# A change to a kernel

A Trainium2 kernel in Tile. Each change is traced through the code before it is run; then its result is given, and at the end why.

## The inputs

The reference program's inputs, by name, type and shape:

~~~text
x: float32 [64, 256, 256]
adj: float32 [256, 256]
L0_gnn_W1: float32 [512, 256]
L0_gnn_b1: float32 [256]
L0_gnn_W2: float32 [256, 1]
L0_gnn_b2: float32 [1]
L0_gnn_Wa: float32 [256, 256]
L0_gnn_ba: float32 [256]
L0_gnn_Wm: float32 [256, 256]
L0_gnn_bm: float32 [256]
L0_gnn_beta1: float32 []
L0_gnn_beta2: float32 []
L0_gnn_beta3: float32 []
L1_gnn_W1: float32 [512, 256]
L1_gnn_b1: float32 [256]
L1_gnn_W2: float32 [256, 1]
L1_gnn_b2: float32 [1]
L1_gnn_Wa: float32 [256, 256]
L1_gnn_ba: float32 [256]
L1_gnn_Wm: float32 [256, 256]
L1_gnn_bm: float32 [256]
L1_gnn_beta1: float32 []
L1_gnn_beta2: float32 []
L1_gnn_beta3: float32 []
L2_gnn_W1: float32 [256, 256]
L2_gnn_W2: float32 [256]
L2_gnn_b2: float32 [1]
L2_gnn_bias2: float32 [256]
L3_gnn_W1: float32 [512, 256]
L3_gnn_b1: float32 [256]
L3_gnn_W2: float32 [256, 1]
L3_gnn_b2: float32 [1]
L3_gnn_Wa: float32 [256, 256]
L3_gnn_ba: float32 [256]
L3_gnn_Wm: float32 [256, 256]
L3_gnn_bm: float32 [256]
L3_gnn_beta1: float32 []
L3_gnn_beta2: float32 []
L3_gnn_beta3: float32 []
~~~

## The kernel

This version passes the check below. Parts that the changes do not touch are left out, as marked.

~~~python
from contextlib import ExitStack
import concourse.bass as bass
import concourse.tile as tile
from concourse import mybir
from concourse.masks import make_identity
from concourse._compat import with_exitstack
FP = mybir.dt.float32
I32 = mybir.dt.int32
AF = mybir.ActivationFunctionType
ALU = mybir.AluOpType
AX = mybir.AxisListType
P = 128
B, N, D = 64, 256, 256
GNN = ("L0_gnn_", "L1_gnn_", "L3_gnn_")
LAST = GNN[2]
LEFT = 64
REST, DIAGONAL, BLOCKS = 0, 1, 5
EARLY = slice(0, BLOCKS + 16)
LATE = slice(BLOCKS + 16, BLOCKS + 32)
REST_OF_IT = (99, 99)
FAST = [(k, 0, i) for k in range(2) for i in range(4)] + [(0, 1, 0), (0, 1, 1)]
FETCHED = [(1, 1, i) for i in range(4)] + [(0, 1, 2), (0, 1, 3)]
COPIES = {0: (4, 2, 1, 0), 1: (6, 2, 1, 0), 3: (8, 2, 0, 1)}
FETCH_U = (-1, 0, 1, 2, 3, 4, 5)
FETCH_AHEAD = 3
VEC = {}
for _l in GNN:
    for _n in ("b1", "W2", "ba", "bm"):
        VEC[_l + _n] = len(VEC)
VEC["L2_gnn_W2"] = len(VEC)
SCA = {}
for _l in GNN:
    for _n in ("b2", "beta1", "beta2", "beta3"):
        SCA[_l + _n] = len(SCA)
SCA["L2_gnn_b2"] = len(SCA)
def blk(c):
    return slice(c * P, (c + 1) * P)
def quarter(q):
    return slice(q * 64, (q + 1) * 64)
class Scratch:
    def __init__(self, t):
        self.t, self.used = t, 0
    def tile(self, shape, dtype, name):
        n = 1
        for x in shape[1:]:
            n *= x
        t = self.t[0 : shape[0], self.used : self.used + n]
        self.used += n
        return t if len(shape) == 2 else t.rearrange("p (x y) -> p x y", y=shape[2])
@with_exitstack
def adj_seq_kernel(ctx: ExitStack, tc: tile.TileContext, a: dict, out: bass.AP):
    nc = tc.nc
    mm = nc.tensor.matmul
    const = ctx.enter_context(tc.tile_pool(name="const", bufs=1))
    ident = const.tile([P, P], FP, name="ident")
    make_identity(nc, ident)
    adj = const.tile([P, 2, N], FP, name="adj")
    nc.sync.dma_start(out=adj, in_=a["adj"].rearrange("(c p) v -> p c v", p=P))
    vecs = const.tile([P, len(VEC), 2], FP, name="vecs")
    nc.scalar.dma_start(out=vecs, in_=a["vecs"])
    scas = const.tile([P, len(SCA)], FP, name="scas")
    nc.scalar.dma_start(out=scas, in_=a["scas"].partition_broadcast(P))
    def row(name, source):
        t = const.tile([P, D], FP, name=name)
        nc.scalar.dma_start(out=t, in_=source.partition_broadcast(P))
        return t
    def vec(name, c):
        return vecs[:, VEC[name], c : c + 1]
    def sca(name):
        return scas[:, SCA[name] : SCA[name] + 1]
    bias2 = row("bias2", a["L2_gnn_bias2"])
    w1, wa, wm, b1row, w2row, zbias = {}, {}, {}, {}, {}, {}
    for l in GNN:
        w1[l] = const.tile([P, 2, 2, D], FP, name=l + "w1")
# ... lines 75 to 80 left out
        for kept, n, beta in ((wm, "Wm", "beta3"), (wa, "Wa", "beta2")):
            kept[l] = const.tile([P, 2, D], FP, name=l + n)
            nc.sync.dma_start(out=kept[l], in_=a[l + n].rearrange("(c p) e -> p c e", p=P))
            nc.gpsimd.tensor_scalar(kept[l], kept[l], sca(l + beta), None, ALU.mult)
        zbias[l] = const.tile([P, 2], FP, name=l + "zbias")
        zb = const.tile([P, 2], FP, name=l + "zb")
# ... lines 87 to 92 left out
    for l in GNN:
        halfb2[l] = const.tile([P, 1], FP, name=l + "halfb2")
        nc.vector.tensor_scalar(halfb2[l], sca(l + "b2"), 0.5, None, ALU.mult)
    twob2 = const.tile([P, 1], FP, name="twob2")
    nc.vector.tensor_scalar(twob2, sca("L2_gnn_b2"), 2.0, None, ALU.mult)
    ones = const.tile([P, P], FP, name="ones")
    nc.gpsimd.memset(ones, 1.0)
    w2q = const.tile([P, 2, D + 1], FP, name="w2q")
    nc.sync.dma_start(out=w2q[:, :, 0:D], in_=a["L2_gnn_W1T"].rearrange("(c p) e -> p c e", p=P))
    qb = const.tile([P, 2, P], FP, name="qb")
    halves = (slice(0, 64), slice(64, P))
    def counts(pool, pc):
        mask = pool.tile([P, 2, N], FP, name="mask")
        nc.vector.tensor_scalar(mask, adj, 0.0, None, ALU.not_equal)
        nc.gpsimd.affine_select(
            out=mask, in_=mask, compare_op=ALU.not_equal, fill=0.0, base=0,
            pattern=[[P, 2], [-1, N]], channel_multiplier=1,
        )
        upto = pool.tile([P, 8, 64], FP, name="upto")
        flat = mask.rearrange("p m v -> p (m v)")
        nc.vector.tensor_tensor_scan(upto.rearrange("p s v -> p (s v)"), flat, flat, 0.0, ALU.add, ALU.bypass)
        past = pool.tile([P, 8], FP, name="past")
        nc.vector.memset(past, 0.0)
        nc.vector.tensor_copy(past[:, 1:8], upto[:, 0:7, 63])
        deg = pool.tile([P, 8], FP, name="deg")
        nc.vector.tensor_tensor(deg, upto[:, :, 63], past, ALU.subtract)
        lower = pool.tile([P, P], FP, name="lower")
        same = pool.tile([P, P], FP, name="same")
        other = pool.tile([P, P], FP, name="other")
        for t in (lower, same, other):
            nc.gpsimd.memset(t, 0.0)
        for h in halves:
            nc.gpsimd.affine_select(
                out=lower[h, h], in_=ones[h, h], compare_op=ALU.is_gt, fill=0.0, base=0,
                pattern=[[1, 64]], channel_multiplier=-1,
            )
            nc.gpsimd.tensor_copy(same[h, h], ones[h, h])
        nc.gpsimd.tensor_copy(other[0:1, 64:P], ones[0:1, 64:P])
        t = pc()
        mm(out=t[:, 0:8], lhsT=lower, rhs=deg, start=True, stop=True)
        mm(out=t[:, 8:16], lhsT=same, rhs=deg, start=True, stop=True)
        first = pool.tile([P, 8], FP, name="first")
        nc.vector.tensor_copy(first, t[:, 0:8])
        last = pool.tile([P, 8], FP, name="last")
        nc.vector.tensor_tensor(last, first, deg, ALU.add)
        over = pool.tile([P, 8], FP, name="over")
        nc.vector.tensor_scalar(over, t[:, 8:16], -128.0, 0.0, ALU.add, ALU.max)
        begin = pool.tile([P, 9], FP, name="begin")
        nc.vector.memset(begin, 0.0)
        nc.vector.tensor_tensor_scan(begin[:, 1:9], over, over, 0.0, ALU.add, ALU.bypass)
        t = pc()
        mm(out=t[:, 0:1], lhsT=other, rhs=begin[:, 8:9], start=True, stop=True)
        nc.vector.tensor_scalar(begin, begin, t[:, 0:1], None, ALU.add)
        number = pool.tile([P, 8, 64], FP, name="number")
        shift = pool.tile([P, 8], FP, name="shift")
        nc.vector.tensor_tensor(shift, first, past, ALU.subtract)
        nc.vector.tensor_tensor(number, upto, shift.unsqueeze(2).to_broadcast([P, 8, 64]), ALU.add)
        nc.vector.tensor_tensor(number, number, mask.rearrange("p m (s v) -> p (m s) v", v=64), ALU.mult)
        return first, last, begin, number
    many = const.tile([1, 1], I32, name="many")
    with tc.tile_pool(name="pc", bufs=2, space=bass.MemoryType.PSUM) as pc, tc.tile_pool(name="cnt", bufs=1) as cnt:
        begin = counts(cnt, lambda: pc.tile([P, 16], FP, tag="pc", name="pc"))[2]
        end = pc.tile([1, 1], FP, name="end")
        mm(out=end, lhsT=ident[:, P - 1 : P], rhs=begin[:, 8:9], start=True, stop=True)
        nc.vector.tensor_scalar(many, end, float(LEFT), None, ALU.is_gt)
        bmrow = cnt.tile([P, D], FP, name="bmrow")
        nc.scalar.dma_start(out=bmrow, in_=a["rows"][VEC[LAST + "bm"]].partition_broadcast(P))
        nc.vector.tensor_scalar(zbrow, zbrow, sca(LAST + "beta2"), None, ALU.mult)
        nc.vector.scalar_tensor_tensor(zbrow, bmrow, sca(LAST + "beta3"), zbrow, ALU.mult, ALU.add)
        w2n = cnt.tile([P, 2, D], FP, name="w2n")
        nc.sync.dma_start(out=w2n, in_=a["L2_gnn_W1"].rearrange("(c p) e -> p c e", p=P))
        t = pc.tile([P, 2], FP, name="qt")
        for m in range(2):
            for c in range(2):
                mm(out=t[:, m : m + 1], lhsT=w2n[:, c, blk(m)], rhs=vec("L2_gnn_W2", c), start=c == 0, stop=c == 1)
        nc.vector.tensor_copy(w2q[:, :, D], t)
        for c in range(2):
            nc.vector.tensor_scalar(qb[:, c, :], ones, w2q[:, c, D : D + 1], None, ALU.mult)
    too_many = nc.values_load(
        many, min_val=0, max_val=1, skip_runtime_bounds_check_because="a comparison's result is 0 or 1"
    )
    def open_pools(stack):
        pool = lambda name, bufs, **k: stack.enter_context(tc.tile_pool(name=name, bufs=bufs, **k))
        k = dict(fm=pool("fm", 2), wk=pool("wk", 2), one=pool("one", 1))
        k["ps"] = pool("ps", 5, space=bass.MemoryType.PSUM)
        k["ga"] = pool("ga", 3, space=bass.MemoryType.PSUM)
        return k
    def stages(pools):
        fm, wk, one, ps, ga = (pools[k] for k in ("fm", "wk", "one", "ps", "ga"))
        def psum():
            return ps.tile([P, 2, 256], FP, tag="ps", name="ps")
        def product(o, lhs, rhs):
            for m in range(2):
                for c in range(2):
                    mm(out=o[:, m, :], lhsT=lhs[:, c, blk(m)], rhs=rhs[:, c, :], start=c == 0, stop=c == 1)
        def flip(o, src):
            for m in range(2):
                for c in range(2):
                    nc.tensor.transpose(o[:, m, blk(c)], src[:, c, blk(m)], ident)
        def hT_tile(st):
            return one.tile([P, 2, 2, N], FP, tag="hT" + st["side"], name="hT")
        def h_tile(st, g):
            return fm.tile([P, 2, D], FP, tag=f"h{g}" + st["side"], name=f"h{g}")
        def load(st):
            st["h"] = []
            st["hT"] = hT_tile(st)
            for g in range(2):
                h = h_tile(st, g)
                b = st["b"] + g
                nc.sync.dma_start(out=h, in_=a["x"][bass.ds(b, 1)].rearrange("b (c p) d -> p (b c) d", p=P))
                nc.sync.dma_start(
                    out=st["hT"][:, :, g, :], in_=a["xT"][bass.ds(b, 1)].rearrange("b (c p) n -> p (b c) n", p=P)
                )
                st["h"].append(h)
        def mixed(st, l):
            mT = one.tile([P, 2, 2, N], FP, tag="mT" + st["side"], name="mT")
            for g in range(2):
                t = psum()
                product(t, st["h"][g], adj)
                nc.vector.tensor_tensor(mT[:, :, g, :], t, st["hT"][:, :, g, :], ALU.mult)
                yield 0
            st["mT"] = mT
        def kept(st, l):
            hb = one.tile([P, 2, 2, N], FP, tag="hb", name="hb")
            for i in range(2):
                if l == LAST:
                    for m in range(2):
                        nc.vector.scalar_tensor_tensor(
                            hb[:, i, m, :], st["h"][i][:, m, :], sca(l + "beta1"), zbrow, ALU.mult, ALU.add
                        )
                else:
                    nc.scalar.activation(
                        hb[:, i], st["hT"][:, i], AF.Identity, bias=zbias[l][:, i : i + 1], scale=sca(l + "beta1")
                    )
            return hb
        def finish(st, l):
            sa, mT = st["sa"], st["mT"]
            few_scores = l == GNN[1]
            hb = kept(st, l)
            aT = one.tile([P, 2, 2, N], FP, tag="aT", name="aT")
            for g in range(2):
                t = psum()
                product(t, st["h"][g], sa[:, :, g, :])
                nc.scalar.copy(aT[:, :, g, :], t)
                yield g if few_scores else 1
            if l == LAST:
                for g in range(2):
                    z = psum()
                    for m in range(2):
                        for j, (w, y) in enumerate(((wm[l], mT), (wa[l], aT))):
                            for c in range(2):
                                mm(out=z[:, m, :], lhsT=y[:, c, g, blk(m)], rhs=w[:, c, :],
                                   start=j == 0 and c == 0, stop=j == 1 and c == 1)
                        yield m * (1 + g)
                    o = h_tile(st, g)
                    nc.vector.tensor_tensor(o, hb[:, g], z, ALU.add)
                    nc.sync.dma_start(
                        out=out[bass.ds(st["b"] + g, 1)].rearrange("b (c p) d -> p (b c) d", p=P), in_=o
                    )
                return
            hT = hT_tile(st)
            for m in range(2):
                z = psum()
                for j, (w, y) in enumerate(((wm[l], mT), (wa[l], aT))):
                    for c in range(2):
                        mm(out=z, lhsT=w[:, c, blk(m)], rhs=y[:, c], start=j == 0 and c == 0, stop=j == 1 and c == 1)
                    if j == 0:
                        yield 0
                nc.vector.tensor_tensor(hT[:, m], hb[:, m], z, ALU.add)
                yield m if few_scores else 1 + m
            st["hT"] = hT
            st["h"] = []
            for g in range(2):
                t = psum()
                flip(t, hT[:, :, g, :])
                h = h_tile(st, g)
                nc.scalar.copy(h, t)
                st["h"].append(h)
                yield 0 if few_scores else (1, 1)
        def attention(st):
            hT = st["hT"]
            f, e, eT = [], [], []
            hb = one.tile([P, 2, 2, N], FP, tag="hb", name="hb")
            logits = one.tile([P, 2, 2, N], FP, tag="mT" + st["side"], name="logits")
            own = one.tile([P, 2, 2], FP, tag="own_f", name="own_f")
            rows = psum()
            for c in range(2):
                mm(out=rows, lhsT=qb[:, c, :], rhs=hT[:, c], start=c == 0, stop=c == 1)
            for g in range(2):
                f.append(one.tile([P, 2, D + 2], FP, tag=f"f{g}", name=f"f{g}"))
                nc.gpsimd.memset(f[g][:, :, D + 1 : D + 2], 1.0)
                e.append(one.tile([P, 2, N], FP, tag=f"e{g}", name=f"e{g}"))
                for m in range(2):
                    t = psum().rearrange("p a b -> p (a b)")
                    for c in range(2):
                        mm(out=t[:, 0 : D + 1], lhsT=hT[:, c, g, blk(m)], rhs=w2q[:, c, :], start=c == 0, stop=c == 1)
                    nc.vector.tensor_scalar(own[:, g, m : m + 1], t[:, D : D + 1], twob2, None, ALU.add)
                    nc.scalar.copy(f[g][:, m, 0 : D + 1], t[:, 0 : D + 1])
                    nc.gpsimd.tensor_tensor(hb[:, g, m, :], st["h"][g][:, m, :], bias2, ALU.add)
                    yield 0
                for m in range(2):
                    nc.scalar.activation(
                        logits[:, g, m, :], rows[:, g, :], AF.Identity, bias=own[:, g, m : m + 1]
                    )
            for g in range(2):
                top = one.tile([P, 2], FP, tag=f"top{g}", name="top")
                nc.vector.scalar_tensor_tensor(e[g], logits[:, g], 0.01, logits[:, g], ALU.mult, ALU.max)
                for m in range(2):
                    nc.vector.tensor_tensor_reduce(
# ... lines 302 to 304 left out
                for m in range(2):
                    nc.scalar.activation(
                        e[g][:, m, :], logits[:, g, m, :], AF.Exp, bias=top[:, m : m + 1], scale=-1.0
                    )
                yield 1 + 2 * g
            st["h"], st["hT"] = [], hT_tile(st)
            def flip_h(g):
                t = psum()
                flip(t, st["h"][g])
                nc.scalar.copy(st["hT"][:, :, g, :], t)
            st["flip"] = flip_h
            for g in range(2):
                t = psum()
                flip(t, e[g])
                eT.append(logits[:, g])
                nc.scalar.copy(eT[g], t)
                yield 1
                h = h_tile(st, g)
                for m in range(2):
                    t = psum().rearrange("p a b -> p (a b)")
                    for c in range(2):
                        mm(out=t[:, 0 : D + 2], lhsT=eT[g][:, c, blk(m)], rhs=f[g][:, c, :], start=c == 0, stop=c == 1)
                    r = one.tile([P, 1], FP, tag="r", name="r")
                    nc.vector.reciprocal(r, t[:, D + 1 : D + 2])
                    nc.vector.scalar_tensor_tensor(h[:, m, :], t[:, 0:D], r, hb[:, g, m, :], ALU.mult, ALU.add)
                    if (g, m) == (1, 0):
                        flip_h(0)
                    yield 0
                st["h"].append(h)
        return dict(psum=psum, product=product, load=load, mixed=mixed, finish=finish, attention=attention)
    def few(stack):
        pools = open_pools(stack)
        wk, one, ga = pools["wk"], pools["one"], pools["ga"]
        s = stages(pools)
        psum, mixed, finish, attention, load = (s[k] for k in ("psum", "mixed", "finish", "attention", "load"))
        pick = one.tile([P, 2, 8, P], FP, name="pick")
        gu = one.tile([P, 2, 8, 64], FP, name="gu")
        gva = one.tile([P, 2, 8, 64], FP, name="gva")
        picko = one.tile([P, 4, P], FP, name="picko")
        guo = one.tile([P, 2, P], FP, name="guo")
        gvo = one.tile([P, N], FP, name="gvo")
        ids_u = one.tile([P, len(FETCHED)], I32, name="ids_u")
        ids_v = one.tile([P, len(FETCHED)], I32, name="ids_v")
        left_u = one.tile([P, 1], I32, name="left_u")
        left_v = one.tile([P, 1], I32, name="left_v")
        tables = stack.enter_context(tc.tile_pool(name="tables", bufs=1, space=bass.MemoryType.DRAM))
        diag = one.tile([P, 2, N], FP, name="diag")
        nc.gpsimd.affine_select(
            out=diag, in_=adj, compare_op=ALU.is_equal, fill=0.0, base=0, pattern=[[P, 2], [-1, N]], channel_multiplier=1
        )
        nc.gpsimd.tensor_scalar(diag, diag, 0.5, None, ALU.mult)
        def edges():
            scratch = Scratch(one.tile([P, len(FAST) * 2 * D], FP, tag="preb", name="scratch"))
            flat = lambda: psum().rearrange("p a b -> p (a b)")
            first, last, begin, number = counts(scratch, flat)
            place = scratch.tile([P, P], FP, name="place")
            nc.gpsimd.iota(place, [[1, P]], base=0, channel_multiplier=0, allow_small_or_imprecise_dtypes=True)
            place1 = scratch.tile([P, P], FP, name="place1")
            nc.gpsimd.iota(place1, [[1, P]], base=1, channel_multiplier=0, allow_small_or_imprecise_dtypes=True)
            every = lambda t: t.unsqueeze(1).to_broadcast([P, 8, P])
            each = lambda t, n=P: t.unsqueeze(2).to_broadcast([P, 8, n])
            since = scratch.tile([P, 8, P], FP, name="since")
            until = scratch.tile([P, 8, P], FP, name="until")
            nc.vector.tensor_tensor(since, every(place), each(first), ALU.is_ge)
            nc.vector.tensor_tensor(until, every(place), each(last), ALU.is_lt)
            for k, h in enumerate(halves):
                nc.vector.tensor_tensor(pick[h, k], since[h], until[h], ALU.mult)
            for m in range(2):
                t = psum().rearrange("p a (b e) -> p (a b) e", e=P)
                ms = slice(4 * m, 4 * m + 4)
                for i in range(4):
                    for k, h in enumerate(halves):
                        mm(out=t[halves[1 - k], i, :], lhsT=number[h, 4 * m + i, :], rhs=pick[h, k, 4 * m + i, :],
                           start=True, stop=True)
                for k in range(2):
# ... lines 380 to 383 left out
            lo = scratch.tile([P, 8], FP, name="lo")
            hi = scratch.tile([P, 8], FP, name="hi")
# ... lines 386 to 399 left out
            over = scratch.tile([P, 8, 64], FP, name="over")
# ... lines 401 to 411 left out
            v0 = scratch.tile([P, 4], FP, name="v0")
            nc.gpsimd.iota(v0, [[64, 4]], base=0, channel_multiplier=0, allow_small_or_imprecise_dtypes=True)
            for k, h in enumerate(halves):
                for m in range(2):
# ... lines 416 to 427 left out
                    if here:
                        i, n = here[0][2], len(here)
                        f = FETCHED.index(here[0])
                        for b, x, ids in ((P * m + 64 * k, gu[:, k, ms, :], ids_u), (None, gv, ids_v)):
# ... lines 432 to 435 left out
                            r = scratch.tile([P, 4], FP, name="r")
# ... lines 437 to 449 left out
            gv = scratch.tile([P, N], FP, name="gv")
            nc.scalar.copy(gv, t[:, 2:4, :].rearrange("p a b -> p (a b)"))
            nc.vector.scalar_tensor_tensor(gvo, gv, 0.5, w[:, 0:N], ALU.mult, ALU.mult)
            nodes, y = (since[:, 2 * i : 2 * i + 2, :].rearrange("p a b -> p (a b)") for i in (1, 2))
            nc.gpsimd.iota(nodes, [[1, N]], base=0, channel_multiplier=0, allow_small_or_imprecise_dtypes=True)
            for x, ids in ((guo.rearrange("p a b -> p (a b)"), left_u), (gv, left_v)):
                nc.vector.tensor_tensor(y, x, nodes, ALU.mult)
                r = scratch.tile([P, 1], FP, name="r")
                nc.vector.tensor_reduce(r, y, AX.X, ALU.add)
                for g, h in enumerate(halves):
                    nc.vector.tensor_scalar(ids[h], r[h], 2.0, float(g), ALU.mult, ALU.add)
        def before(st, l):
            hT = st["hT"]
            pu = one.tile([P, 2, 2, D], FP, tag="pu" + st["side"], name="pu")
            pv = one.tile([P, 2, 2, D], FP, tag="pv" + st["side"], name="pv")
            pre = one.tile([P, len(FAST), 2 * D], FP, tag="pre" + st["side"], name="pre")
            flat = lambda t: t.rearrange("p m g d -> p m (g d)")
            order = [(m, g) for m in range(2) for g in range(2)]
            if l == LAST:
                order = [(m, g) for g in range(2) for m in range(2)]
            st["tables"] = [
                tables.tile([N, 2 * D], FP, tag="table" + t + st["side"], name="table" + t) for t in "uv"
            ]
            st["pu"], st["pv"], st["pre"] = pu, pv, pre
            for m, g in order:
                if l == LAST and (m, g) == (1, 0):
                    st["flip"](1)
                t = psum()
                for c in range(2):
                    mm(out=t, lhsT=hT[:, c, g, blk(m)], rhs=w1[l][:, c], start=c == 0, stop=c == 1)
                nc.scalar.copy(pu[:, m, g, :], t[:, 0, :])
                nc.vector.tensor_tensor(pv[:, m, g, :], t[:, 1, :], b1row[l], ALU.add)
                if m == 0:
                    h = halves[0]
                    nc.scalar.copy(pre[h, 0:4, g * D : g * D + D], t[h, 0:1, :].to_broadcast([64, 4, D]))
                if g == 1 and m == 0:
                    for rows, x in zip(st["tables"], (pu, pv)):
                        nc.sync.dma_start(out=rows[blk(m)], in_=flat(x)[:, m])
                if g == 1:
                    rows_v(st, 2 * m, 2, 0)
                yield 1 - m if l != LAST else 0, 1
            for rows, x in zip(st["tables"], (pu, pv)):
                nc.sync.dma_start(out=rows[blk(1)], in_=flat(x)[:, 1])
            yield REST_OF_IT
            yield from mixed(st, l)
        def scores(st, l):
            pu, pv, pre = st["pu"], st["pv"], st["pre"]
            raw = wk.tile([P, LATE.stop], FP, tag="raw", name="raw")
            val = wk.tile([P, LATE.stop], FP, tag="val", name="val")
            rm = one.tile([P, 2, 8, 2, 64], FP, tag="rm", name="rm")
            ro = one.tile([P, N], FP, tag="ro", name="ro")
            st["val"], st["rm"], st["ro"] = val, rm, ro
            def rated(t, i):
                junk = wk.tile([P, D], FP, tag="junk", name="junk")
                nc.vector.scalar_tensor_tensor(
                    junk, t, 0.0, w2row[l], ALU.max, ALU.mult, accum_out=raw[:, i : i + 1]
                )
            def both(t, *cols):
                for g in range(2):
                    rated(t[:, g, :], cols[g])
            def scaled(o, x, i, n):
                nc.gpsimd.tensor_tensor(o, x, val[:, i : i + n].unsqueeze(2).to_broadcast(list(x.shape)), ALU.mult)
            own = one.tile([P, 2, 2, D], FP, tag="own", name="own")
            nc.gpsimd.tensor_tensor(own, pu, pv, ALU.add)
            left = one.tile([P, D], FP, tag="left", name="left")
            fetched = one.tile([P, len(FETCHED), 2, D], FP, tag="fetched", name="fetched")
            pick_of = lambda f: (
                (left, left_u, left_v) if f < 0 else
                (fetched[:, f].rearrange("p g d -> p (g d)"), ids_u[:, f : f + 1], ids_v[:, f : f + 1])
            )
            table_of = lambda t, f: t.rearrange("n (g d) -> (n g) d", g=2) if f < 0 else t
            fetches = []
            for n in range(len(FETCH_U) + FETCH_AHEAD):
                for f, t, op in ((n, 0, ALU.bypass), (n - FETCH_AHEAD, 1, ALU.add)):
                    if 0 <= f < len(FETCH_U):
                        f = FETCH_U[f]
                        to, *ids = pick_of(f)
                        fetches.append((to, table_of(st["tables"][t], f), ids[t], op))
            def fetch(n):
                for to, rows, ids, op in fetches[:n]:
                    nc.gpsimd.indirect_dma_start(
                        out=to, out_offset=None, in_=rows,
                        in_offset=bass.IndirectOffsetOnAxis(ap=ids, axis=0), compute_op=op,
                    )
                del fetches[:n]
            def tile_scores(t, k, m, i):
                col = BLOCKS + 16 * m + 4 * k + i
                both(t, col, col + 8)
            def rated_all(cols, m):
                nc.scalar.activation(val[:, cols], raw[:, cols], AF.Tanh, bias=halfb2[l], scale=0.5)
                nc.scalar.add(val[:, cols], val[:, cols], 1.0)
                if m == 0:
                    scaled(ro.unsqueeze(1), gvo.unsqueeze(1), REST, 1)
                for g in range(2):
                    for k in range(2):
                        ms = slice(4 * m, 4 * m + 4)
                        scaled(rm[:, k, ms, g, :], gva[:, k, ms, :], BLOCKS + 16 * m + 8 * g + 4 * k, 4)
            def made():
                for n, (k, m, i) in enumerate(FAST):
                    t = ga.tile([P, 2, D], FP, tag="ga", name="ga")
                    mm(out=t, lhsT=pick[:, k, 4 * m + i, :], rhs=pre[:, n], start=True, stop=True)
                    tile_scores(t, k, m, i)
                    fetch(2)
                    if n in COPIES:
                        f, tiles, k, m = COPIES[n]
                        rows_u(st, f, tiles, k, m)
                        rows_v(st, f, tiles, k)
                    if n in (2, 4):
                        both(own[:, n // 4], DIAGONAL + n - 2, DIAGONAL + n - 1)
                    if n == 7:
                        rated(left, REST)
                        rated_all(EARLY, 0)
                    yield
            def got():
                for f, block in enumerate(FETCHED):
                    tile_scores(fetched[:, f], *block)
                    if f == 4:
                        early(st)
                    yield
            return made(), got(), lambda: rated_all(LATE, 1)
        def rows_u(st, f, n, k, m):
            h = halves[k]
            nc.scalar.copy(
                st["pre"][h, f : f + n],
                st["pu"][h, m].rearrange("p g d -> p (g d)").unsqueeze(1).to_broadcast([64, n, 2 * D]),
            )
        def rows_v(st, f, n, k):
            for n in range(f, f + n):
                i = FAST[n][2]
                nc.scalar.copy(
                    st["pre"][halves[1 - k], n], st["pv"][halves[i % 2], i // 2].rearrange("p g d -> p (g d)")
                )
        def early(st):
            val, ro = st["val"], st["ro"]
            sa = one.tile([P, 2, 2, N], FP, tag="sa", name="sa")
            sides = [psum(), psum()]
            for m in range(2):
                for g, h in enumerate(halves):
                    mm(out=sides[g][:, m, :], lhsT=guo[h, m, :], rhs=ro[h, :], start=True, stop=True)
            for m in range(2):
                for g in range(2):
                    c = DIAGONAL + 2 * m + g
                    nc.vector.scalar_tensor_tensor(
                        sa[:, m, g, :], diag[:, m, :], val[:, c : c + 1], sides[g][:, m, :], ALU.mult, ALU.add
                    )
            st["sa"] = sa
        def spread(st, l):
            rm, sa = st["rm"], st["sa"]
            for m in range(2):
                t = psum()
                for i in range(4):
                    for k, h in enumerate(halves):
                        mm(out=t[h, :, quarter(i)], lhsT=gu[:, k, 4 * m + i, :], rhs=rm[:, k, 4 * m + i],
                           start=True, stop=True)
                nc.vector.tensor_tensor(sa[:, m], sa[:, m], t, ALU.add)
            yield 1 if l == GNN[1] else 2
        def after(st, l):
            yield 1
            yield from spread(st, l)
            yield from finish(st, l)
        def stream(side, starts):
            sts = [{"b": b, "side": side} for b in starts]
            load(sts[0])
            short = [before(sts[0], GNN[0])]
            for i, st in enumerate(sts):
                yield short, (st, GNN[0])
                yield [after(st, GNN[0]), before(st, GNN[1])], (st, GNN[1])
                yield [after(st, GNN[1]), attention(st), before(st, GNN[2])], (st, GNN[2])
                short = [after(st, GNN[2])]
                if i + 1 < len(sts):
                    load(sts[i + 1])
                    short.append(before(sts[i + 1], GNN[0]))
            yield short, None
        def steps(short):
            for g in short:
                yield from g
        def beside(heavy, light):
            made, got, end = scores(*heavy)
            n = 0
            for step in light:
                p, f = step if isinstance(step, tuple) else (step, 0)
                while p > 0 or f > 0:
                    if p > 0 or n < 8:
                        n += 1
                        next(made, None)
                    if f > 0 and n > 8:
                        next(got, None)
                    p, f = p - 1, f - 1
            for tiles in (made, got):
                for _ in tiles:
                    pass
            end()
        one_, two = stream("a", range(0, B, 4)), stream("b", range(2, B, 4))
        a_, b_ = next(one_), next(two)
        for _ in steps(a_[0]):
            pass
        edges()
        while a_[1] is not None:
            beside(a_[1], steps(b_[0]))
            a_ = next(one_)
            beside(b_[1], steps(a_[0]))
            b_ = next(two)
        for _ in steps(b_[0]):
            pass
    def many_edges(stack):
        pools = open_pools(stack)
        wk, ga = pools["wk"], pools["ga"]
        hidp = stack.enter_context(tc.tile_pool(name="hid", bufs=8))
# ... lines 658 to 660 left out
        for l in GNN:
            sel[l] = pools["one"].tile([P, 2, 63], FP, name=l + "sel")
            nc.gpsimd.memset(sel[l], 0.0)
            for c in range(2):
                nc.vector.tensor_copy(sel[l][:, c, 31:32], vec(l + "W2", c))
        def all_scores(st, l):
            st["sa"] = pools["one"].tile([P, 2, 2, N], FP, tag="sa", name="sa")
            for g in range(2):
# ... lines 669 to 671 left out
                pu = wk.tile([P, 2, N], FP, tag="pu", name="pu")
# ... lines 673 to 676 left out
                pv = wk.tile([P, 2, N], FP, tag="pv", name="pv")
                nc.vector.tensor_copy(pv, t)
                acc = ga.tile([P, 2, N], FP, tag="ga", name="acc")
                n = 0
                for i in range(32):
                    for k in range(2):
                        for q in range(4):
                            r = 32 * q + i
                            hid = hidp.tile([P, 2, N], FP, tag="hid", name="hid")
# ... lines 686 to 694 left out
                x = wk.tile([P, 2, N], FP, tag="x", name="x")
# ... lines 696 to 716 left out
def kernel(**inputs):
# ... lines 718 to 732 left out
    for k, v in laid.items():
        v = np.ascontiguousarray(v)
        arrays[f"in_{k}_dram"] = v
        aps[k] = nc.dram_tensor(f"in_{k}_dram", v.shape, mybir.dt.from_np(v.dtype), kind="ExternalInput").ap()
    out = nc.dram_tensor("out_0_dram", (B, N, D), FP, kind="ExternalOutput").ap()
# ... lines 738 to 742 left out
~~~

## The check

Each version is built for the chip and then run in the instruction-level simulator with its race detector on. The run must end, and the outputs must be finite and agree with the reference within bounds. A version can fail by a data race, a semaphore race, a deadlock, NaN or inf, wrong values, a read of memory that it has not written, or a refusal by the build. The simulator fills memory that was never written with NaN and refuses most reads of bytes that still belong to an earlier tile. Tile gives a tile its slot at its first write; tiles of one tag take their slots in the order in which the code first writes them, while other ready work may be reordered; a deadlock over slots is found when the kernel is built.

## Change 1, to the kernel above

~~~diff
--- before.py
+++ after.py
@@ -1,4 +1,4 @@
-from contextlib import ExitStack
+from contextlib import ExitStack, nullcontext
 import concourse.bass as bass
 import concourse.tile as tile
 from concourse import mybir
@@ -18,11 +18,11 @@
 EARLY = slice(0, BLOCKS + 16)
 LATE = slice(BLOCKS + 16, BLOCKS + 32)
 REST_OF_IT = (99, 99)
-FAST = [(k, 0, i) for k in range(2) for i in range(4)] + [(0, 1, 0), (0, 1, 1)]
-FETCHED = [(1, 1, i) for i in range(4)] + [(0, 1, 2), (0, 1, 3)]
-COPIES = {0: (4, 2, 1, 0), 1: (6, 2, 1, 0), 3: (8, 2, 0, 1)}
-FETCH_U = (-1, 0, 1, 2, 3, 4, 5)
-FETCH_AHEAD = 3
+FAST = [(0, 0, 2), (0, 0, 3)] + [(0, 1, i) for i in range(4)] + [(1, 0, 2), (1, 0, 3)]
+FETCHED = [(k, 0, i) for k in range(2) for i in (0, 1)] + [(1, 1, i) for i in range(4)]
+FIRST = 4
+FETCHES = [(f, 0) for f in range(4)] + [(f, 1) for f in range(4)]
+FETCHES += [(-1, 0), (4, 0), (5, 0), (6, 0), (-1, 1), (7, 0), (4, 1), (5, 1), (6, 1), (7, 1)]
 VEC = {}
 for _l in GNN:
     for _n in ("b1", "W2", "ba", "bm"):
@@ -38,14 +38,15 @@
 def quarter(q):
     return slice(q * 64, (q + 1) * 64)
 class Scratch:
-    def __init__(self, t):
-        self.t, self.used = t, 0
+    def __init__(self, *free):
+        self.free = [[t, 0, size] for t, size in free]
     def tile(self, shape, dtype, name):
         n = 1
         for x in shape[1:]:
             n *= x
-        t = self.t[0 : shape[0], self.used : self.used + n]
-        self.used += n
+        it = next(x for x in self.free if x[1] + n <= x[2])
+        t = it[0][0 : shape[0], it[1] : it[1] + n]
+        it[1] += n
         return t if len(shape) == 2 else t.rearrange("p (x y) -> p x y", y=shape[2])
 @with_exitstack
 def adj_seq_kernel(ctx: ExitStack, tc: tile.TileContext, a: dict, out: bass.AP):
@@ -179,6 +180,9 @@
         return k
     def stages(pools):
         fm, wk, one, ps, ga = (pools[k] for k in ("fm", "wk", "one", "ps", "ga"))
+        feats = [one.tile([P, 2, D + 2], FP, name=f"f{g}") for g in range(2)]
+        for f in feats:
+            nc.gpsimd.memset(f[:, :, D + 1 : D + 2], 1.0)
         def psum():
             return ps.tile([P, 2, 256], FP, tag="ps", name="ps")
         def product(o, lhs, rhs):
@@ -234,7 +238,7 @@
                 t = psum()
                 product(t, st["h"][g], sa[:, :, g, :])
                 nc.scalar.copy(aT[:, :, g, :], t)
-                yield g if few_scores else 1
+                yield 0 if few_scores else (1, g)
             if l == LAST:
                 for g in range(2):
                     z = psum()
@@ -243,7 +247,7 @@
                             for c in range(2):
                                 mm(out=z[:, m, :], lhsT=y[:, c, g, blk(m)], rhs=w[:, c, :],
                                    start=j == 0 and c == 0, stop=j == 1 and c == 1)
-                        yield m * (1 + g)
+                        yield m * (1 + g), m * g
                     o = h_tile(st, g)
                     nc.vector.tensor_tensor(o, hb[:, g], z, ALU.add)
                     nc.sync.dma_start(
@@ -259,28 +263,29 @@
                     if j == 0:
                         yield 0
                 nc.vector.tensor_tensor(hT[:, m], hb[:, m], z, ALU.add)
-                yield m if few_scores else 1 + m
+                yield m if few_scores else (2 * m, 1)
             st["hT"] = hT
             st["h"] = []
             for g in range(2):
                 t = psum()
                 flip(t, hT[:, :, g, :])
                 h = h_tile(st, g)
-                nc.scalar.copy(h, t)
+                if l == GNN[1]:
+                    nc.vector.tensor_tensor(h, t, bias2.unsqueeze(1).to_broadcast([P, 2, D]), ALU.add)
+                else:
+                    nc.scalar.copy(h, t)
                 st["h"].append(h)
-                yield 0 if few_scores else (1, 1)
+                yield 0 if few_scores else (g, 1 - g)
         def attention(st):
-            hT = st["hT"]
-            f, e, eT = [], [], []
-            hb = one.tile([P, 2, 2, N], FP, tag="hb", name="hb")
+            hT, f = st["hT"], feats
+            e, eT = [], []
+            hb = st["h"]
             logits = one.tile([P, 2, 2, N], FP, tag="mT" + st["side"], name="logits")
             own = one.tile([P, 2, 2], FP, tag="own_f", name="own_f")
             rows = psum()
             for c in range(2):
                 mm(out=rows, lhsT=qb[:, c, :], rhs=hT[:, c], start=c == 0, stop=c == 1)
             for g in range(2):
-                f.append(one.tile([P, 2, D + 2], FP, tag=f"f{g}", name=f"f{g}"))
-                nc.gpsimd.memset(f[g][:, :, D + 1 : D + 2], 1.0)
                 e.append(one.tile([P, 2, N], FP, tag=f"e{g}", name=f"e{g}"))
                 for m in range(2):
                     t = psum().rearrange("p a b -> p (a b)")
@@ -288,7 +293,6 @@
                         mm(out=t[:, 0 : D + 1], lhsT=hT[:, c, g, blk(m)], rhs=w2q[:, c, :], start=c == 0, stop=c == 1)
                     nc.vector.tensor_scalar(own[:, g, m : m + 1], t[:, D : D + 1], twob2, None, ALU.add)
                     nc.scalar.copy(f[g][:, m, 0 : D + 1], t[:, 0 : D + 1])
-                    nc.gpsimd.tensor_tensor(hb[:, g, m, :], st["h"][g][:, m, :], bias2, ALU.add)
                     yield 0
                 for m in range(2):
                     nc.scalar.activation(
@@ -318,7 +322,7 @@
                 flip(t, e[g])
                 eT.append(logits[:, g])
                 nc.scalar.copy(eT[g], t)
-                yield 1
+                yield 1 - g, g
                 h = h_tile(st, g)
                 for m in range(2):
                     t = psum().rearrange("p a b -> p (a b)")
@@ -326,10 +330,10 @@
                         mm(out=t[:, 0 : D + 2], lhsT=eT[g][:, c, blk(m)], rhs=f[g][:, c, :], start=c == 0, stop=c == 1)
                     r = one.tile([P, 1], FP, tag="r", name="r")
                     nc.vector.reciprocal(r, t[:, D + 1 : D + 2])
-                    nc.vector.scalar_tensor_tensor(h[:, m, :], t[:, 0:D], r, hb[:, g, m, :], ALU.mult, ALU.add)
+                    nc.vector.scalar_tensor_tensor(h[:, m, :], t[:, 0:D], r, hb[g][:, m, :], ALU.mult, ALU.add)
                     if (g, m) == (1, 0):
                         flip_h(0)
-                    yield 0
+                    yield 0, g
                 st["h"].append(h)
         return dict(psum=psum, product=product, load=load, mixed=mixed, finish=finish, attention=attention)
     def few(stack):
@@ -354,7 +358,10 @@
         )
         nc.gpsimd.tensor_scalar(diag, diag, 0.5, None, ALU.mult)
         def edges():
-            scratch = Scratch(one.tile([P, len(FAST) * 2 * D], FP, tag="preb", name="scratch"))
+            scratch = Scratch(*(
+                (one.tile([P, n * 2 * D], FP, tag=tag + "b", name="scratch"), n * 2 * D)
+                for tag, n in (("pre", len(FAST)), ("fetched", FIRST))
+            ))
             flat = lambda: psum().rearrange("p a b -> p (a b)")
             first, last, begin, number = counts(scratch, flat)
             place = scratch.tile([P, P], FP, name="place")
@@ -470,7 +477,10 @@
             st["tables"] = [
                 tables.tile([N, 2 * D], FP, tag="table" + t + st["side"], name="table" + t) for t in "uv"
             ]
-            st["pu"], st["pv"], st["pre"] = pu, pv, pre
+            own = one.tile([P, 2, 2, D], FP, tag="own", name="own")
+            st["pu"], st["pv"], st["pre"], st["own"] = pu, pv, pre, own
+            t = one.tile([P, FIRST, 2, D], FP, tag="fetched" + st["side"], name="fetched")
+            st["fetched"] = [t[:, f] for f in range(FIRST)]
             for m, g in order:
                 if l == LAST and (m, g) == (1, 0):
                     st["flip"](1)
@@ -479,21 +489,21 @@
                     mm(out=t, lhsT=hT[:, c, g, blk(m)], rhs=w1[l][:, c], start=c == 0, stop=c == 1)
                 nc.scalar.copy(pu[:, m, g, :], t[:, 0, :])
                 nc.vector.tensor_tensor(pv[:, m, g, :], t[:, 1, :], b1row[l], ALU.add)
-                if m == 0:
-                    h = halves[0]
-                    nc.scalar.copy(pre[h, 0:4, g * D : g * D + D], t[h, 0:1, :].to_broadcast([64, 4, D]))
-                if g == 1 and m == 0:
+                if g == 1:
                     for rows, x in zip(st["tables"], (pu, pv)):
                         nc.sync.dma_start(out=rows[blk(m)], in_=flat(x)[:, m])
+                    if m == 0:
+                        fetch(st, FETCHES[: 2 * FIRST])
+                nc.vector.tensor_tensor(own[:, m, g, :], t[:, 0, :], pv[:, m, g, :], ALU.add)
                 if g == 1:
-                    rows_v(st, 2 * m, 2, 0)
-                yield 1 - m if l != LAST else 0, 1
-            for rows, x in zip(st["tables"], (pu, pv)):
-                nc.sync.dma_start(out=rows[blk(1)], in_=flat(x)[:, 1])
+                    if m == 0:
+                        rows_u(st, 0, 2, 0, 0)
+                    rows_v(st, 2 - 2 * m, 2, 0)
+                yield 0, m
             yield REST_OF_IT
             yield from mixed(st, l)
         def scores(st, l):
-            pu, pv, pre = st["pu"], st["pv"], st["pre"]
+            pre = st["pre"]
             raw = wk.tile([P, LATE.stop], FP, tag="raw", name="raw")
             val = wk.tile([P, LATE.stop], FP, tag="val", name="val")
             rm = one.tile([P, 2, 8, 2, 64], FP, tag="rm", name="rm")
@@ -507,66 +517,71 @@
             def both(t, *cols):
                 for g in range(2):
                     rated(t[:, g, :], cols[g])
-            def scaled(o, x, i, n):
-                nc.gpsimd.tensor_tensor(o, x, val[:, i : i + n].unsqueeze(2).to_broadcast(list(x.shape)), ALU.mult)
-            own = one.tile([P, 2, 2, D], FP, tag="own", name="own")
-            nc.gpsimd.tensor_tensor(own, pu, pv, ALU.add)
-            left = one.tile([P, D], FP, tag="left", name="left")
-            fetched = one.tile([P, len(FETCHED), 2, D], FP, tag="fetched", name="fetched")
-            pick_of = lambda f: (
-                (left, left_u, left_v) if f < 0 else
-                (fetched[:, f].rearrange("p g d -> p (g d)"), ids_u[:, f : f + 1], ids_v[:, f : f + 1])
-            )
-            table_of = lambda t, f: t.rearrange("n (g d) -> (n g) d", g=2) if f < 0 else t
-            fetches = []
-            for n in range(len(FETCH_U) + FETCH_AHEAD):
-                for f, t, op in ((n, 0, ALU.bypass), (n - FETCH_AHEAD, 1, ALU.add)):
-                    if 0 <= f < len(FETCH_U):
-                        f = FETCH_U[f]
-                        to, *ids = pick_of(f)
-                        fetches.append((to, table_of(st["tables"][t], f), ids[t], op))
-            def fetch(n):
-                for to, rows, ids, op in fetches[:n]:
-                    nc.gpsimd.indirect_dma_start(
-                        out=to, out_offset=None, in_=rows,
-                        in_offset=bass.IndirectOffsetOnAxis(ap=ids, axis=0), compute_op=op,
-                    )
-                del fetches[:n]
+            own = st["own"]
+            st["left"] = left = one.tile([P, D], FP, tag="left", name="left")
+            t = one.tile([P, len(FETCHED) - FIRST, 2, D], FP, tag="fetched", name="fetched")
+            st["fetched"] += [t[:, f] for f in range(len(FETCHED) - FIRST)]
+            fetched = st["fetched"]
+            fetch(st, FETCHES[2 * FIRST :])
             def tile_scores(t, k, m, i):
                 col = BLOCKS + 16 * m + 4 * k + i
                 both(t, col, col + 8)
             def rated_all(cols, m):
                 nc.scalar.activation(val[:, cols], raw[:, cols], AF.Tanh, bias=halfb2[l], scale=0.5)
-                nc.scalar.add(val[:, cols], val[:, cols], 1.0)
+                st["rated"] = nc.scalar.add(val[:, cols], val[:, cols], 1.0)
                 if m == 0:
-                    scaled(ro.unsqueeze(1), gvo.unsqueeze(1), REST, 1)
+                    nc.scalar.mul(ro, gvo, val[:, REST : REST + 1])
                 for g in range(2):
                     for k in range(2):
                         ms = slice(4 * m, 4 * m + 4)
-                        scaled(rm[:, k, ms, g, :], gva[:, k, ms, :], BLOCKS + 16 * m + 8 * g + 4 * k, 4)
+                        i = BLOCKS + 16 * m + 8 * g + 4 * k
+                        nc.vector.tensor_tensor(
+                            rm[:, k, ms, g, :], gva[:, k, ms, :],
+                            val[:, i : i + 4].unsqueeze(2).to_broadcast([P, 4, 64]), ALU.mult
+                        )
             def made():
                 for n, (k, m, i) in enumerate(FAST):
                     t = ga.tile([P, 2, D], FP, tag="ga", name="ga")
                     mm(out=t, lhsT=pick[:, k, 4 * m + i, :], rhs=pre[:, n], start=True, stop=True)
                     tile_scores(t, k, m, i)
-                    fetch(2)
-                    if n in COPIES:
-                        f, tiles, k, m = COPIES[n]
-                        rows_u(st, f, tiles, k, m)
-                        rows_v(st, f, tiles, k)
-                    if n in (2, 4):
-                        both(own[:, n // 4], DIAGONAL + n - 2, DIAGONAL + n - 1)
-                    if n == 7:
+                    if n < 3:
+                        with tc.issue_after(past[-1]) if past else nullcontext():
+                            rows_u(st, 2 * n + 2, 2, n // 2, 1 - n // 2)
+                            if n:
+                                rows_v(st, 2 * n + 2, 2, n // 2)
+                    if n < 2:
+                        both(own[:, n], DIAGONAL + 2 * n, DIAGONAL + 2 * n + 1)
+                    yield
+            def got(made):
+                for f, block in enumerate(FETCHED):
+                    if f == FIRST:
+                        for _ in made:
+                            yield
                         rated(left, REST)
                         rated_all(EARLY, 0)
-                    yield
-            def got():
-                for f, block in enumerate(FETCHED):
-                    tile_scores(fetched[:, f], *block)
-                    if f == 4:
+                    tile_scores(fetched[f], *block)
+                    if f == FIRST + 1:
                         early(st)
                     yield
-            return made(), got(), lambda: rated_all(LATE, 1)
+            def end():
+                rated_all(LATE, 1)
+                past.append(st["rated"].ins)
+            made = made()
+            return made, got(made), end
+        def fetch(st, what):
+            for f, x in what:
+                rows = st["tables"][x]
+                if f < 0:
+                    to, ids = st["left"], (left_u, left_v)[x]
+                    rows = rows.rearrange("n (g d) -> (n g) d", g=2)
+                else:
+                    to, ids = st["fetched"][f].rearrange("p g d -> p (g d)"), (ids_u, ids_v)[x][:, f : f + 1]
+                    if f < FIRST:
+                        rows = rows[blk(0)]
+                nc.gpsimd.indirect_dma_start(
+                    out=to, out_offset=None, in_=rows, in_offset=bass.IndirectOffsetOnAxis(ap=ids, axis=0),
+                    compute_op=(ALU.bypass, ALU.add)[x],
+                )
         def rows_u(st, f, n, k, m):
             h = halves[k]
             nc.scalar.copy(
@@ -625,25 +640,24 @@
                 yield from g
         def beside(heavy, light):
             made, got, end = scores(*heavy)
-            n = 0
             for step in light:
                 p, f = step if isinstance(step, tuple) else (step, 0)
                 while p > 0 or f > 0:
-                    if p > 0 or n < 8:
-                        n += 1
+                    if p > 0:
                         next(made, None)
-                    if f > 0 and n > 8:
+                    if f > 0:
                         next(got, None)
                     p, f = p - 1, f - 1
-            for tiles in (made, got):
+            for tiles in (got, made):
                 for _ in tiles:
                     pass
             end()
+        past = []
         one_, two = stream("a", range(0, B, 4)), stream("b", range(2, B, 4))
         a_, b_ = next(one_), next(two)
+        edges()
         for _ in steps(a_[0]):
             pass
-        edges()
         while a_[1] is not None:
             beside(a_[1], steps(b_[0]))
             a_ = next(one_)
~~~

### Trace

**1. The hunks in order.**
- Import of `nullcontext`.
- `FAST` shrinks to 8 blocks, `FETCHED` grows to 8; `FIRST`, `FETCHES` are new.
- `Scratch` takes several regions, first fit.
- `feats`: two lasting tiles `f0`, `f1`, column D+1 set once.
- `finish`: new yields; for `GNN[1]`, `h` gets `bias2` added on VectorE.
- `attention`: `hb` is `st["h"]`; memset and GpSimd add removed; new yields.
- `edges`: scratch lies on tags `preb` and `fetchedb`.
- `before`: writes `own` (tag `own`), tag `fetched`+side, table stores, eight early fetches, new `pre` copies.
- `scores`: ten fetches at once, scaling moved to ScalarE and VectorE, new `made`, `got`, `end`, `issue_after`.
- `fetch`: new, uses `rows[blk(0)]` for `f < FIRST`.
- `beside` simplified; `past`; `edges()` moved ahead of the first steps.

**2. Are all 16 blocks scored once?** `FAST` has (0,0,2..3), (0,1,0..3), (1,0,2..3). `FETCHED` has (0,0,0..1), (1,0,0..1), (1,1,0..3). Together they cover every (k,m,i). `EARLY` is columns 0..20. Columns 1..4 come from `n < 2`, the m=0 blocks from n=0,1,6,7 and f=0..3, column 0 from `rated(left, REST)`. At `f == FIRST`, `for _ in made` drains `made` before `rated_all(EARLY, 0)`. `got` is suspended at a yield whenever `beside` calls `next(made, None)`, so no generator is re-entered. `end()` follows both drains, so `LATE` is full.

**3. Who writes `pre[:, n]`?**
- n=0,1 (k=0, m=0, i=2,3): `rows_u(st, 0, 2, 0, 0)` at (0,1); `rows_v(st, 0, 2, 0)` at (1,1) reads `pv[:, 1]`, complete by then.
- n=2,3 (k=0, m=1, i=0,1): `rows_v(st, 2, 2, 0)` at (0,1) reads `pv[:, 0]`; `made` n=0 gives `rows_u(st, 2, 2, 0, 1)`.
- n=4,5: `made` n=1 gives `rows_u(st, 4, 2, 0, 1)` and `rows_v(st, 4, 2, 0)`.
- n=6,7 (k=1, m=0): `made` n=2 gives `rows_u(st, 6, 2, 1, 0)` and `rows_v(st, 6, 2, 1)`.

Both halves precede each matmul. The `LAST` order (0,0),(1,0),(0,1),(1,1) also has both g written at each `g == 1` trip.

**4. Do the early fetches stay inside written rows?** They follow the store of `rows[blk(0)]` at (0,1). For f=0..3, m=0, so u is `P * m + 64 * k` plus a local index, below 128. With i in (0,1), v lies in quarters 0 and 1, also below 128. The sliced source starts at row 0, so the indices keep their meaning, and the later store to `blk(1)` is disjoint. The lines that build `ids_u`, `ids_v` are partly left out; the printed `i, n = here[0][2], len(here)` needs contiguous groups, and the three new groups are contiguous. `edges()` now precedes the first `before`, so the ids are written first.

**5. Bypass before add?** For every f, including -1, the `(f, 0)` entry precedes `(f, 1)` in `FETCHES`. The Trainium skill, "DMA: Bandwidth & Descriptors", states that one queue does not order two DMAs and that accumulation must issue from GpSimd. These issue from `nc.gpsimd`, and both name the same slice of one tile, so Tile's write-after-write tracking places the wait. The ten later fetches read whole tables, stored in full inside `before`, which has ended when `scores` starts.

**6. Tag `own`: one slot, both sides.** In the first `beside`, side b's `before` writes `own[:, 0, 0]` ahead of any yield, while side a's `own` is read later, at `made` n=0 and n=1. Does this close a cycle? The write waits for the slot. Side a's reads need `raw` and `junk` slots in order. The earlier `junk` writers are `got` f=0,1,2 and `made` n=0,1, which need `fetcheda`, `pre[:, 0:2]` of side a and `ga` slots, none dependent on side b. Side b holds four of five `ps` slots meanwhile; `early` needs two, but comes after those reads and the release. `past` is empty, so no added edge. Ready work may be reordered, and the slot frees. In every later `beside`, `after` yields 1 and then `spread` yields 1 or 2, so n=0,1 are traced before `before` begins.

**7. Other shared tags.** `sa` is first written at f=5. With `after` of L0 or `LAST`, the readers (`spread`, both `aT` products) end at yield (1,1), when `got` has reached f=0. With L1 they end with `got` not started. `rm` is first written at f=4, after `spread`. `fetched` and `left` were last read in the previous `scores`. All releases come from earlier code.

**8. `issue_after(past[-1])`.** The edge runs from ScalarE copies to the previous `end()`'s add, which depends only on earlier work; from the second `beside` on no earlier instruction waits on a later release. No cycle forms.

**9. `bias2` folded into `h`.** After `finish(GNN[1])`, the stream runs `attention`, whose only use of the old `st["h"]` is `hb[g]`; it then rebinds `st["h"]`. Values equal the removed add. Slots of tag `h{g}`+side, two each: load A, L0 B, L1 A, attention B. Slot B's readers (`mixed`, the `aT` product of L1) are done, so `h` and `hb[g]` live side by side. The next load takes A after attention's read. The caller in `many_edges` is left out.

**10. `feats`.** Each tile has its own name. `nc.scalar.copy(f[g][:, m, 0 : D + 1], ...)` leaves column D+1 alone, so the ones persist. Rewrites wait on earlier matmul reads of the same tile.

**11. Operands.** The `own` add and the `bias2` add each take one PSUM input, the limit that the Trainium skill, "PSUM — Partial Sum Buffer", sets for VectorE. The ScalarE and VectorE reads of one bank of `t` are serialised by Tile's bank tracking. The `own` add reads `pv[:, m, g, :]` just written on VectorE, a tracked dependency. The `rm` product has two SBUF inputs both starting at partition 0. `nc.scalar.mul(ro, gvo, val[:, REST : REST + 1])` is a per-partition scale, which ACTIVATE takes. Whether the builder's `mul` accepts it, and whether `.ins` exists, is not printed.

**12. Scratch fit.** `counts` takes 1977 elements, `place` and `place1` bring 2233, `since` 3257. `until` would end at 4281 > 4096 and goes to the second region. That leaves 839 + 1024. The old region left 5120 − 4281 = 839 for the same tiles; one more group adds 8 elements. It fits.

**13. SBUF.** `pre` falls from 40 to 32 KiB; fetched tiles rise from 12 to 24 KiB: +4 KiB. Printed tiles: `const` about 38.5, `fm` 16, `wk` 2.6, `one` about 144.5, about 202 KiB against about 208. The margin is about 6 KiB, with some `const` lines left out.

**14. Weighing.** No fault follows from the printed lines. The riskiest new access is the early gather from the half-written tables, closed by `rows = rows[blk(0)]` and the choice of m=0, i in (0,1). Next is the shared `own` slot in the first `beside`, free of a cycle by step 6. Remaining doubt lies in space and two builder calls. The version is expected to pass.

Verdict before the run: it passes the check (chance of passing: 77 in 100).

### Result

The version passed the check.

## Why change 1 passed

A near version read memory that it had not written, or went out of bounds:

~~~text
RuntimeError: Attempt to read data for sbuf tensor ids_u_6818 (id: 1659) accessed memory that's uninitialized
~~~

From that version to this one:

~~~diff
--- before.py
+++ after.py
@@ -553,7 +553,9 @@
                         both(own[:, n], DIAGONAL + 2 * n, DIAGONAL + 2 * n + 1)
                     yield
-            def got():
+            def got(made):
                 for f, block in enumerate(FETCHED):
                     if f == FIRST:
+                        for _ in made:
+                            yield
                         rated(left, REST)
                         rated_all(EARLY, 0)
@@ -565,5 +567,6 @@
                 rated_all(LATE, 1)
                 past.append(st["rated"].ins)
-            return made(), got(), end
+            made = made()
+            return made, got(made), end
         def fetch(st, what):
             for f, x in what:
@@ -646,5 +649,5 @@
                         next(got, None)
                     p, f = p - 1, f - 1
-            for tiles in (made, got):
+            for tiles in (got, made):
                 for _ in tiles:
                     pass
@@ -653,7 +656,7 @@
         one_, two = stream("a", range(0, B, 4)), stream("b", range(2, B, 4))
         a_, b_ = next(one_), next(two)
+        edges()
         for _ in steps(a_[0]):
             pass
-        edges()
         while a_[1] is not None:
             beside(a_[1], steps(b_[0]))
~~~

The easiest place to break was the early gather. The change moves `fetch(st, FETCHES[: 2 * FIRST])` into `before`, at the trip (m, g) = (0, 1). For f = 0..3 it reads `ids_u[:, f : f + 1]` and `ids_v[:, f : f + 1]`. In the printed code these tiles are handed to a writer only inside `edges()` (`for b, x, ids in ((P * m + 64 * k, gu[:, k, ms, :], ids_u), (None, gv, ids_v))`).

The rule, from the code: Tile orders a read after the writes traced before it; a read traced ahead of its first writer waits on nothing. The line that keeps it right is `edges()` placed ahead of `for _ in steps(a_[0]):`.

The near version left `edges()` after that loop. Side a's first `before` then issued the entry (0, 0) of `FETCHES`, which takes `ids_u`, with nothing yet written. The message names that tile: "sbuf tensor ids_u_6818 ... accessed memory that's uninitialized". On a chip the gather would likely take stale bytes as row indices (not run). The other hunks of the diff make `got` drain `made` before `rated_all(EARLY, 0)` and touch no index tile.

The same order stood in the original kernel. It was safe there because every fetch lay in `scores`, first called from `beside`, after `edges()`.

The trace in hindsight. The forecast was right. Step 4 decided it: "`edges()` now precedes the first `before`, so the ids are written first". Step 14 ranked half-written tables and the `own` slot as riskiest and did not name this order, where the near version broke.

One figure is mislabelled: step 13 gives `const` about 38.5 KiB as printed tiles, but the printed allocations come to about 31.5 KiB; the other 7 KiB match `b1row`, `w2row` and `zbrow`, whose allocations are left out. Recounted: 1977, 2233, 3257, 4281, 839; `pre` two tiles, 40 to 32 KiB; fetched 12 to 24 KiB.

Steps 4, 9, 12 and 13 rested partly on left-out lines; "one more group adds 8 elements" was a guess from one printed `r`. The pass settles, for build and simulator only, the space, the scratch fit, `nc.scalar.mul` with a per-partition scale, `.ins`, and the `own` slot of step 6.

To carry over. When an indirect DMA is moved into an earlier stage, find the code that writes its index tile and check that it is traced ahead of the first trip of that stage, the prologue before the main loop included.
